# A change to a kernel

A Trainium2 kernel in Tile for eight cores. Each change is traced through the code before it is run; then its result is given, and at the end why.

## The inputs

From the reference program:

~~~python
kernel_name = 'mk_adj_ffn_d1_adj_r2_0e735d'
~~~

The reference program's inputs, by name, type and shape, before any split over the cores:

~~~text
x: bfloat16 [32, 256, 128]
adj: bfloat16 [256, 256]
L0_gnn_Wg0: bfloat16 [128, 128]
L0_gnn_bg0: bfloat16 [128]
L0_gnn_Wg1: bfloat16 [128, 128]
L0_gnn_bg1: bfloat16 [128]
L0_gnn_Wih: bfloat16 [4, 512, 128]
L0_gnn_Whh: bfloat16 [4, 512, 128]
L0_gnn_bih: bfloat16 [4, 512]
L0_gnn_bhh: bfloat16 [4, 512]
L0_ffn_router_w: bfloat16 [32, 128]
L0_ffn_router_b: bfloat16 [32]
L0_ffn_W1: bfloat16 [32, 128, 32]
L0_ffn_b1: bfloat16 [32, 32]
L0_ffn_W2: bfloat16 [32, 32, 128]
L0_ffn_b2: bfloat16 [32, 128]
~~~

## The kernel

This version passes the check below.

~~~python
from concourse import mybir
import concourse.bass as bass
F = mybir.ActivationFunctionType
ALU = mybir.AluOpType
f32 = mybir.dt.float32
bf = mybir.dt.bfloat16
f16 = mybir.dt.float16
u32 = mybir.dt.uint32
EPS = 1e-5
BIG = 1e30
NB = 4
T = 256
D = 128
def input_shard_spec():
    return {"x": (("core_a", "core_b", "hbm"), None, None)}
def kernel(tc, ins, outs):
    nc = tc.nc
    v, a, g, pe = nc.vector, nc.scalar, nc.gpsimd, nc.tensor
    out = outs[0]
    P = "L0_gnn_"
    Q = "L0_ffn_"
    x = ins["x"]
    with (
        tc.tile_pool(name="const", bufs=1) as cp,
        tc.tile_pool(name="work", bufs=2) as wp,
        tc.tile_pool(name="psum", bufs=1, space=bass.MemoryType.PSUM) as pp,
        tc.tile_pool(name="psumg", bufs=1, space=bass.MemoryType.PSUM) as pg,
    ):
        def ps(n="ps", tag="ga", bufs=4, dt=f32):
            return pp.tile([128, 512 if dt == f32 else 1024], dt, tag=tag, name=n, bufs=bufs)
        rot = [0]
        def psw(n="pw", dt=f32):
            rot[0] ^= 1
            return ps(n, ("fs", "po")[rot[0]], 1, dt)
        def psg(b, n="gates"):
            return pg.tile([128, 512], f32, tag=f"g{b}", name=n, offset=2048 * b)
        def psg2(q, n="gates2"):
            return pg.tile([128, 4, 256], f32, tag=f"gg{q}", name=n, offset=4096 * q)
        def psh(n="pk", dt=f32):
            return ps(n, "fh", 2, dt)
        X = cp.tile([128, NB, 2, D], bf, name="X")
        X2 = cp.tile([128, 2, 4, D], bf, name="X2")
        adjn = cp.tile([128, 2, T], bf, name="adjn")
        Wg0 = cp.tile([128, D], bf, name="Wg0")
        Wg1 = cp.tile([128, D], bf, name="Wg1")
        bg0b = cp.tile([128, D], bf, name="bg0b")
        bg1b = cp.tile([128, D], bf, name="bg1b")
        Wih = cp.tile([128, 4, 4, D], bf, name="Wih")
        Whh = cp.tile([128, 3, 4, D], bf, name="Whh")
        BT = cp.tile([128, 4, D], bf, name="BT")
        rw = cp.tile([32, D], bf, name="rw")
        rbb = cp.tile([128, 32], bf, name="rbb")
        W1 = cp.tile([128, 32, 32], bf, name="W1")
        W2 = cp.tile([128, 8, D], bf, name="W2")
        E = cp.tile([128, 32, 32], bf, name="E")
        B2 = cp.tile([128, D], bf, name="B2")
        identb = cp.tile([128, 128], bf, name="identb")
        identh = cp.tile([128, 128], f16, name="identh")
        J = cp.tile([128, 128], bf, name="J")
        ones = cp.tile([128, 128], bf, name="ones")
        half = cp.tile([128, 2], f32, name="half")
        iota = cp.tile([128, 32], f32, name="iota")
        warm = cp.tile([128, 1], f32, name="warm")
        wz = cp.tile([128, 512], bf, name="wz")
        xv = x.rearrange("b (p t) d -> p b t d", t=2)
        wihv = ins[P + "Wih"].rearrange("s (p r) h -> p s r h", r=4)
        whhv = ins[P + "Whh"][1:4].rearrange("s (p r) h -> p s r h", r=4)
        def ld(dst, src_):
            nc.sync.dma_start(out=dst, in_=src_)
        ld(X[:, 0:1], xv[:, 0:1])
        a.dma_start(out=adjn[:], in_=ins["adj"][:, :].rearrange("(c p) s -> p c s", p=128))
        ld(X[:, 1:2], xv[:, 1:2])
        ld(X[:, 2:4], xv[:, 2:4])
        v.memset(ones[:], 1.0)
        v.memset(half[:, 0:1], 0.5)
        v.memset(half[:, 1:2], -0.5)
        v.memset(wz[:], 0.0)
        a.activation(warm[:], half[:, 0:1], F.Sigmoid)
        g.affine_select(identb[:], ones[:], pattern=[[1, 128]], compare_op=ALU.is_equal, fill=0.0, base=0, channel_multiplier=-1)
        v.memset(BT[:], 0.0)
        ld(Wg0[:], ins[P + "Wg0"][:, :])
        ld(bg0b[:], ins[P + "bg0"][None, :].to_broadcast([128, D]))
        ld(Wg1[:], ins[P + "Wg1"][:, :])
        ld(bg1b[:], ins[P + "bg1"][None, :].to_broadcast([128, D]))
        ld(Wih[:, 0:1], wihv[:, 0:1])
        ld(BT[0:128:32, :, :], ins[P + "bih"].rearrange("s (q h) -> q s h", q=4))
        ld(BT[1:128:32, :, :], ins[P + "bhh"].rearrange("s (q h) -> q s h", q=4))
        ld(Wih[:, 1:2], wihv[:, 1:2])
        ld(Whh[:, 0:1], whhv[:, 0:1])
        ld(Wih[:, 2:4], wihv[:, 2:4])
        ld(Whh[:, 1:3], whhv[:, 1:3])
        ld(W1[:], ins[Q + "W1"].rearrange("e d j -> d e j"))
        ld(rw[:], ins[Q + "router_w"][:, :])
        ld(rbb[:], ins[Q + "router_b"][None, :].to_broadcast([128, 32]))
        ld(X2[:], x.rearrange("(q b) (w r) d -> (b w) q r d", q=2, r=4))
        ld(W2[:], ins[Q + "W2"].rearrange("e j d -> (e j) d").rearrange("(k p) d -> p k d", p=128))
        slot_q = [1, 0, 3, 2]
        IND = {}
        def mkind(N):
            IND[N] = cp.tile([128, 4 * N], bf, name=f"ind{N}")
            g.memset(IND[N][:], 0.0)
            for s_ in range(4):
                q = slot_q[s_]
                r_ = g.memset(IND[N][32 * q:32 * q + 32, s_ * N:(s_ + 1) * N], 1.0)
            return r_
        XN = cp.tile([128, NB, 2, D], f16, name="XN")
        adjT = cp.tile([128, 2, T], bf, name="adjT")
        RS = cp.tile([128, T], f16, name="RS")
        JWg0 = cp.tile([128, D], f16, name="JWg0")
        WihT = cp.tile([128, 4, 4, D], bf, name="WihT")
        WhhT = cp.tile([128, 3, 4, D], bf, name="WhhT")
        HG = cp.tile([128, NB, T], f16, name="HG")
        marks = {}
        sts = [cp.tile([128, 2, 6], f32, name=f"st{b}") for b in range(NB)]
        mvs = [cp.tile([128, 2, 2], f32, name=f"mv{b}") for b in range(NB)]
        ves = [cp.tile([128, 2], f32, name=f"ve{b}") for b in range(NB)]
        rss = [cp.tile([128, 2], f32, name=f"rs{b}") for b in range(NB)]
        zs = [cp.tile([128, T], f16, name=f"zs{b}") for b in range(NB)]
        h1s = [cp.tile([128, T], f16, name=f"h1s{b}") for b in range(NB)]
        us = [cp.tile([128, 2, D], f16, name=f"us{b}") for b in range(NB)]
        pt_ = {}
        def wtrans(src_, dst, s, eng, mk=None):
            if mk is not None:
                with tc.issue_after(mk["pe"].ins), tc.issue_after(mk["v"].ins):
                    return wtrans(src_, dst, s, eng)
            pw = psw("pw", bf)
            for r in range(4):
                pe.transpose(pw[:, r * D:(r + 1) * D], src_[:, s, r, :], identb[:])
            o = dst[:, s].rearrange("k q (h r) -> k q h r", r=4)
            i = pw[:, 0:4 * D].rearrange("k (r q h) -> k q h r", r=4, q=4)
            if eng is a:
                a.activation(o, i, F.Copy)
            else:
                v.tensor_copy(o, i)
        def stats(b):
            for t in range(2):
                v.bn_stats(out=sts[b][:, t, :], in_=X[:, b, t, :])
            for t in range(2):
                v.bn_aggr(out=mvs[b][:, t, :], in_=sts[b][:, t, :])
            v.tensor_scalar(out=ves[b][:], in0=mvs[b][:, :, 1], scalar1=EPS, scalar2=None, op0=ALU.add)
            return g.tensor_tensor(out=rss[b][:], in0=ves[b][:], in1=half[:, 1:2].to_broadcast([128, 2]), op=ALU.pow)
        def xnorm(b, eng):
            for t in range(2):
                if eng is a:
                    a.activation(XN[:, b, t, :], X[:, b, t, :], F.Copy, scale=rss[b][:, t:t + 1])
                else:
                    v.tensor_scalar(out=XN[:, b, t, :], in0=X[:, b, t, :], scalar1=rss[b][:, t:t + 1], scalar2=None, op0=ALU.mult)
        def evac(eng, o, i, relu=False):
            if eng is a:
                return a.activation(o, i, F.Relu if relu else F.Copy)
            if relu:
                return v.tensor_scalar(out=o, in0=i, scalar1=0.0, scalar2=None, op0=ALU.max)
            return v.tensor_copy(o, i)
        def fill(o):
            pe.matmul(o, lhsT=ones[:], rhs=wz[:, 0:o.shape[-1]], start=True, stop=True)
        def zmm(b, n):
            z = pt_["z", b] = psh("z")
            for _ in range(n):
                fill(z[:, 256:512])
            for t in range(2):
                pe.matmul(z[:, 0:T], lhsT=XN[:, b, t, :], rhs=adjT[:, t, :], start=(t == 0), stop=(t == 1))
        def h1a(b):
            h1 = pt_["h1", b] = psg(b, "h1")
            pe.matmul(h1[:, 0:T], lhsT=bg0b[:], rhs=RS[:], start=True, stop=False)
        def h1b(b):
            pe.matmul(pt_["h1", b][:, 0:T], lhsT=JWg0[:], rhs=zs[b][:], start=False, stop=True)
        def umm(b):
            u = pt_["u", b] = psh("u")
            for t in range(2):
                pe.matmul(u[:, t * D:(t + 1) * D], lhsT=h1s[b][:, t::2], rhs=Wg1[:], start=True, stop=True)
        def h2a(b):
            h2 = pt_["h2", b] = psg(b, "h2")
            pe.matmul(h2[:, 0:T], lhsT=bg1b[:], rhs=RS[:], start=True, stop=False)
        def h2b(b):
            for t in range(2):
                marks["pe"] = pe.matmul(pt_["h2", b][:, 0:T], lhsT=us[b][:, t, :], rhs=adjT[:, t, :], start=False, stop=(t == 1))
        def ez(b, eng):
            evac(eng, zs[b][:], pt_["z", b][:, 0:T])
        def eh1(b, eng):
            evac(eng, h1s[b][:], pt_["h1", b][:, 0:T], True)
        def eu(b, eng):
            marks["v" if eng is v else "a"] = evac(eng, us[b][:], pt_["u", b][:, 0:2 * D].rearrange("p (t d) -> p t d", t=2))
        def eh2(b, eng):
            marks["v" if eng is v else "a"] = evac(eng, HG[:, b, :], pt_["h2", b][:, 0:T], True)
        ET = mybir.EngineType
        with tc.manual_schedule(engines={ET.PE, ET.DVE, ET.Activation, ET.Pool}):
            wps = psw("wps")
            for i in range(5):
                fill(wps[:])
            stats(0)
            v.tensor_scalar(out=J[:], in0=identb[:], scalar1=1.0 / 128, scalar2=None, op0=ALU.subtract)
            pt = psw("pt_adj", bf)
            for t in range(2):
                for c in range(2):
                    pe.transpose(pt[:, t * T + c * 128:t * T + c * 128 + 128], adjn[:, c, t::2], identb[:])
            a.activation(adjT[:], pt[:, 0:2 * T].rearrange("p (t s) -> p t s", t=2), F.Copy)
            stats(1)
            mkind(128)
            wps = psw("wps2")
            fill(wps[:])
            pj = psw("pj")
            pe.matmul(pj[:, 0:D], lhsT=J[:], rhs=Wg0[:], start=True, stop=True)
            prs = psw("prs")
            for t in range(2):
                pe.matmul(prs[:, 0:T], lhsT=ones[:], rhs=adjT[:, t, :], start=(t == 0), stop=(t == 1))
            a.activation(RS[:], prs[:, 0:T], F.Copy, scale=1.0 / 128)
            a.activation(JWg0[:], pj[:, 0:D], F.Copy)
            xnorm(0, v)
            stats(2)
            zmm(0, 0)
            xnorm(1, v)
            pow_ = stats(3)
            h1a(0)
            ez(0, a)
            zmm(1, 2)
            h1b(0)
            xnorm(2, v)
            xnorm(3, v)
            eh1(0, a)
            ez(1, a)
            h1a(1)
            umm(0)
            h1b(1)
            h2a(0)
            eu(0, a)
            zmm(2, 1)
            wtrans(Wih, WihT, 0, v)
            h2b(0)
            ez(2, v)
            eh1(1, a)
            umm(1)
            h2a(1)
            h1a(2)
            eh2(0, a)
            h1b(2)
            zmm(3, 0)
            eu(1, a)
            eh1(2, v)
            h2b(1)
            ez(3, v)
            umm(2)
            h2a(2)
            h1a(3)
            eh2(1, a)
            h1b(3)
            eu(2, v)
            h2b(2)
            eh1(3, v)
            umm(3)
            h2a(3)
            eh2(2, v)
            eu(3, v)
            h2b(3)
            eh2(3, v)
        v.tensor_copy(identh[:], identb[:])
        hP = [cp.tile([128, 2 * T], f16, name=f"hP{q}") for q in range(2)]
        h4 = [cp.tile([128, 128], f16, name=f"h4_{q}") for q in range(2)]
        Cst, Hst, cnt = {}, {}, {}
        def lstm_step(b, p, N, nw, xin, hout, first, last, ck, alt=False):
            nm = f"{b}_{p}{cnt.setdefault((b, p), 0)}"
            cnt[b, p] += 1
            off = 1 if first else 0
            pt = psh("gates") if alt else psg(b)
            pe.matmul(pt[:, 0:(4 - off) * N], lhsT=BT[:, p - 1, :], rhs=IND[N][:, off * N:4 * N], start=True, stop=False)
            for s in range(off, 4):
                o = (s - off) * N
                marks["pe"] = pe.matmul(pt[:, o:o + nw], lhsT=WihT[:, p - 1, slot_q[s], :], rhs=xin, start=False, stop=first and s == 3)
            if not first:
                for s in range(4):
                    o = s * N
                    marks["pe"] = pe.matmul(pt[:, o:o + nw], lhsT=WhhT[:, p - 2, slot_q[s], :], rhs=Hst[ck][:, 0:nw], start=False, stop=s == 3)
            S = wp.tile([128, 3 * 128], f16, tag=f"S{b}", name="S" + nm)
            if first:
                CG = wp.tile([128, 2 * 128], f16, tag=f"CG{b}", name="CG")
            else:
                CG = Cst[ck]
            a.activation(CG[:, N:2 * N], pt[:, (3 - off) * N:(4 - off) * N], F.Tanh)
            a.activation(S[:, off * N:3 * N], pt[:, 0:(3 - off) * N], F.Sigmoid)
            cn = wp.tile([128, 2 * 128], f16, tag=f"CG{b}", name="c" + nm)
            if first:
                marks["v"] = v.tensor_tensor(out=cn[:, 0:N], in0=S[:, N:2 * N], in1=CG[:, N:2 * N], op=ALU.mult)
            else:
                pr_ = wp.tile([128, 2 * 128], f16, tag=f"pr{b}", name="pr" + nm)
                v.tensor_tensor(out=pr_[:, 0:2 * N], in0=S[:, 0:2 * N], in1=CG[:, 0:2 * N], op=ALU.mult)
                marks["v"] = v.tensor_tensor(out=cn[:, 0:N], in0=pr_[:, 0:N], in1=pr_[:, N:2 * N], op=ALU.add)
            tcn = wp.tile([128, 128], f16, tag=f"tc{b}", name="tc" + nm)
            a.activation(tcn[:, 0:N], cn[:, 0:N], F.Tanh)
            if last:
                v.tensor_tensor(out=hout, in0=S[:, 2 * N:2 * N + nw], in1=tcn[:, 0:nw], op=ALU.mult)
            else:
                hs = wp.tile([128, 128], f16, tag=f"hs{b}", name="hs" + nm)
                v.tensor_tensor(out=hs[:, 0:N], in0=S[:, 2 * N:3 * N], in1=tcn[:, 0:N], op=ALU.mult)
                Hst[ck] = hs
                Cst[ck] = cn
        def pair_step(q, p, t):
            first, last = t == 0, t == p - 1
            N = 170 if p == 3 else 128
            nm = f"{q}p_{p}{t}"
            off = 1 if first else 0
            hv = hP[q][:].rearrange("h (b n) -> h b n", b=2)
            nw = 256 // p
            hv = hv[:, :, 0:nw * p].rearrange("h b (w p) -> h p b w", p=p)
            xin = hv[:, t]
            hout = h4[q][:] if p == 4 else hv[:, p - 1]
            b2 = lambda ap: ap.rearrange("h (b w) -> h b w", b=2)
            if p == 3:
                gt = psg2(q)
                slots = [gt[:, s_, 0:N] for s_ in range(4)]
                banks = ((0, 1), (2, 3))
            else:
                gt = psg(2 * q + t % 2, "gates")[:].rearrange("p (s n) -> p s n", s=4)
                slots = [gt[:, s_, :] for s_ in range(4)]
                banks = ((0, 1, 2, 3),)
            for bk in banks:
                ss = [s_ for s_ in bk if s_ >= off]
                pe.matmul(gt[:, ss[0]:ss[-1] + 1, 0:N], lhsT=BT[:, p - 1, :], rhs=IND[N][:].rearrange("k (s n) -> k s n", s=4)[:, ss[0]:ss[-1] + 1, :], start=True, stop=False)
                for s_ in ss:
                    marks["pe"] = pe.matmul(b2(slots[s_]), lhsT=WihT[:, p - 1, slot_q[s_], :], rhs=xin, start=False, stop=first and s_ == ss[-1])
            if not first:
                for bk in reversed(banks):
                    for s_ in bk:
                        marks["pe"] = pe.matmul(slots[s_], lhsT=WhhT[:, p - 2, slot_q[s_], :], rhs=Hst[nmq(q)], start=False, stop=s_ == bk[-1])
            S = wp.tile([128, 3, N], f16, tag=f"SP{q}", name="S" + nm)
            if first:
                CG = wp.tile([128, 2 * N], f16, tag=f"CGP{q}", name="CG" + nm)
            else:
                CG = Cst[nmq(q)]
            a.activation(CG[:, N:2 * N], slots[3], F.Tanh)
            a.activation(S[:, off:3, :], gt[:, off:3, 0:N], F.Sigmoid)
            cn = wp.tile([128, 2 * N], f16, tag=f"CGP{q}", name="c" + nm)
            if first:
                marks["v"] = v.tensor_tensor(out=cn[:, 0:N], in0=S[:, 1, :], in1=CG[:, N:2 * N], op=ALU.mult)
            else:
                pr_ = wp.tile([128, 2 * N], f16, tag=f"prP{q}", name="pr" + nm)
                v.tensor_tensor(out=pr_[:], in0=S[:, 0:2, :].rearrange("p s n -> p (s n)"), in1=CG[:], op=ALU.mult)
                marks["v"] = v.tensor_tensor(out=cn[:, 0:N], in0=pr_[:, 0:N], in1=pr_[:, N:2 * N], op=ALU.add)
            tcn = wp.tile([128, N], f16, tag=f"tcP{q}", name="tc" + nm)
            a.activation(tcn[:], cn[:, 0:N], F.Tanh)
            if last:
                if p == 4:
                    v.tensor_tensor(out=hout, in0=S[:, 2, :], in1=tcn[:], op=ALU.mult)
                else:
                    v.tensor_tensor(out=hout, in0=b2(S[:, 2, :]), in1=b2(tcn[:]), op=ALU.mult)
            else:
                hs = wp.tile([128, N], f16, tag=f"hsP{q}", name="hs" + nm)
                v.tensor_tensor(out=hs[:], in0=S[:, 2, :], in1=tcn[:], op=ALU.mult)
                Hst[nmq(q)] = hs[:]
                Cst[nmq(q)] = cn
        def nmq(q):
            return ("pair", q)
        def both2(p, t):
            for q in range(2):
                pair_step(q, p, t)
        def hb(b):
            return hP[b // 2][:, (b % 2) * T:(b % 2 + 1) * T]
        def stage(q, p, N, nw, t):
            for b in (2 * q, 2 * q + 1):
                hv = hb(b)[:, 0:nw * p].rearrange("h (w p) -> h p w", p=p)
                last = t == p - 1
                ho = h4[q][:, (b % 2) * 64:(b % 2) * 64 + 64] if p == 4 else hv[:, p - 1, :]
                lstm_step(b, p, N, nw, hv[:, t, :], ho, t == 0, last, b)
        def stage1(q):
            for hf in range(2):
                for b in (2 * q, 2 * q + 1):
                    sl = slice(hf * 128, hf * 128 + 128)
                    lstm_step(b, 1, 128, 128, HG[:, b, sl], hb(b)[:, sl], True, True, b, alt=hf == 1)
        def both(p, N, nw, t):
            for q in range(2):
                stage(q, p, N, nw, t)
        for hf in range(2):
            for b in range(NB):
                sl = slice(hf * 128, hf * 128 + 128)
                lstm_step(b, 1, 128, 128, HG[:, b, sl], hb(b)[:, sl], True, True, b)
            if hf == 0:
                m0 = dict(marks)
        wtrans(Wih, WihT, 1, v, m0)
        wtrans(Whh, WhhT, 0, v, m0)
        with tc.issue_after(pow_.ins):
            mkind(170)
        both(2, 128, 128, 0)
        m1 = dict(marks)
        wtrans(Wih, WihT, 2, v, m1)
        both(2, 128, 128, 1)
        m1 = dict(marks)
        wtrans(Whh, WhhT, 1, v, m1)
        xT = [cp.tile([128, 4, 128], bf, name=f"xT{q}") for q in range(2)]
        Qts = [cp.tile([128, 4, 128], f16, name=f"Qt{q}") for q in range(2)]
        with tc.issue_after(pow_.ins):
            g.iota(iota[:], pattern=[[1, 32]], base=0, channel_multiplier=0, allow_small_or_imprecise_dtypes=True)
            g.memset(E[:], 0.0)
            g.memset(E[0:32], -BIG)
            g.memset(B2[:], 0.0)
            for q in range(2):
                g.memset(Qts[q][:], 0.0)
            nc.sync.dma_start(out=E[32:64], in_=ins[Q + "b1"][None, :, :].to_broadcast([32, 32, 32]))
            nc.sync.dma_start(out=B2[32:64], in_=ins[Q + "b2"][:, :])
            g.affine_select(E[0:32], E[0:32], pattern=[[1, 32], [0, 32]], compare_op=ALU.is_equal, fill=0.0, base=0, channel_multiplier=-1)
            g.affine_select(E[32:64], E[32:64], pattern=[[1, 32], [0, 32]], compare_op=ALU.is_equal, fill=0.0, base=0, channel_multiplier=-1)
        both2(3, 0)
        m2 = dict(marks)
        wtrans(Wih, WihT, 3, v, m2)
        with tc.issue_after(m2["pe"].ins), tc.issue_after(m2["v"].ins):
            for q in range(2):
                pxt = psh("pxt", bf)
                for r in range(4):
                    pe.transpose(pxt[:, r * 128:(r + 1) * 128], X2[:, q, r, :], identb[:])
                v.tensor_copy(xT[q][:], pxt[:, 0:512].rearrange("p (r n) -> p r n", r=4))
            W1c = cp.tile([128, 1024], bf, name="W1c")
            for i in range(2):
                pw1 = psh("pw1")
                pe.matmul(pw1[:], lhsT=J[:], rhs=W1[:].rearrange("p e j -> p (e j)")[:, i * 512:(i + 1) * 512], start=True, stop=True)
                a.activation(W1c[:, i * 512:(i + 1) * 512], pw1[:], F.Copy)
            RT = cp.tile([128, 32], bf, name="RT")
            Rc = cp.tile([128, 32], f16, name="Rc")
            prw = psw("prw", bf)
            pe.transpose(prw[:, 0:32], rw[:], identb[0:32, 0:32])
            v.tensor_copy(RT[:], prw[:, 0:32])
            prc = psw("prc")
            pe.matmul(prc[:, 0:32], lhsT=J[:], rhs=RT[:], start=True, stop=True)
            v.tensor_copy(Rc[:], prc[:, 0:32])
        both2(3, 1)
        m2 = dict(marks)
        wtrans(Whh, WhhT, 2, v, m2)
        both2(3, 2)
        every = [[cp.tile([128, 8, 2, D], bf, name=f"every{q}_{i}") for i in range(2)] for q in range(2)]
        ov = out.rearrange("(R q b) (w r) d -> q (b w) R r d", q=2, b=2, r=4)
        Ef = E[:].rearrange("p e j -> p (e j)")
        st_ = {}
        RR = ((0, 1), (2,), (3,))
        mines = {}
        with tc.collective(replica_groups=[list(range(8))], shared_outs=[e[:] for q in every for e in q], sems=6) as cc:
            def front(q, rr, pstag):
                nr, r0 = len(rr), rr[0]
                N = nr * 128
                n = f"_{q}{r0}"
                tail = nr == 1
                fs = ps("fs", pstag, 1) if isinstance(pstag, str) else psg(pstag, "fs")
                src_ = [h4[q][:] if r == 3 else hP[q][:, r::4] for r in rr]
                for i in range(nr):
                    pe.matmul(fs[:, i * 128:(i + 1) * 128], lhsT=src_[i], rhs=identh[:], start=True, stop=True)
                x1T = cp.tile([128, nr, 128], f16, name="x1T" + n)
                if tail:
                    v.tensor_tensor(out=x1T[:, 0, :], in0=xT[q][:, 3, :], in1=h4[q][:], op=ALU.add)
                else:
                    g.tensor_tensor(out=x1T[:], in0=xT[q][:, 0:nr, :], in1=hP[q][:].rearrange("h (n r) -> h r n", r=4)[:, 0:nr, :], op=ALU.add)
                x1 = cp.tile([128, nr, 128], f32, name="x1" + n)
                v.tensor_tensor(out=x1[:], in0=X2[:, q, r0:r0 + nr, :], in1=fs[:, 0:N].rearrange("p (r n) -> p r n", r=nr), op=ALU.add)
                st = cp.tile([128, nr, 6], f32, name="st" + n)
                mv = cp.tile([128, nr, 2], f32, name="mv" + n)
                ve = cp.tile([128, nr], f32, name="ve" + n)
                sd = cp.tile([128, nr], f32, name="sd" + n)
                rs = cp.tile([128, nr], f32, name="rs" + n)
                for i in range(nr):
                    v.bn_stats(out=st[:, i, :], in_=x1[:, i, :])
                for i in range(nr):
                    v.bn_aggr(out=mv[:, i, :], in_=st[:, i, :])
                v.tensor_scalar(out=ve[:], in0=mv[:, :, 1], scalar1=EPS, scalar2=None, op0=ALU.add)
                g.tensor_tensor(out=sd[:], in0=ve[:], in1=half[:, 0:1].to_broadcast([128, nr]), op=ALU.pow)
                pl = fs[:, 384:384 + 32 * nr]
                for i in range(nr):
                    pe.matmul(pl[:, i * 32:(i + 1) * 32], lhsT=x1T[:, i, :], rhs=Rc[:], start=True, stop=True)
                L = cp.tile([128, nr, 32], f32, name="L" + n)
                m8 = cp.tile([128, nr, 8], f32, name="m8" + n)
                i8 = cp.tile([128, nr, 8], u32, name="i8" + n)
                if tail:
                    v.scalar_tensor_tensor(out=L[:, 0, :], in0=rbb[:], scalar=sd[:, 0:1], in1=pl, op0=ALU.mult, op1=ALU.add)
                else:
                    v.tensor_tensor(out=L[:], in0=rbb[:][:, None, :].to_broadcast([128, nr, 32]), in1=sd[:][:, :, None].to_broadcast([128, nr, 32]), op=ALU.mult)
                    v.tensor_tensor(out=L[:], in0=L[:], in1=pl.rearrange("p (r e) -> p r e", r=nr), op=ALU.add)
                for i in range(nr):
                    v.max(m8[:, i, :], L[:, i, :])
                for i in range(nr):
                    v.max_index(i8[:, i, :], m8[:, i, :], L[:, i, :])
                Qt = Qts[q][:, r0:r0 + nr, :]
                v.tensor_tensor(out=Qt[:, :, 0:32], in0=iota[:][:, None, :].to_broadcast([128, nr, 32]), in1=i8[:, :, 0:1].to_broadcast([128, nr, 32]), op=ALU.not_equal)
                v.scalar_tensor_tensor(out=Qt[:, :, 32:64], in0=Qt[:, :, 0:32], scalar=0.0, in1=sd[:][:, :, None].to_broadcast([128, nr, 32]), op0=ALU.is_equal, op1=ALU.mult)
                v.reciprocal(rs[:], sd[:])
                for i in range(nr):
                    pe.matmul(fs[:, i * 128:(i + 1) * 128], lhsT=Qt[:, i, :], rhs=identh[:], start=True, stop=True)
                QT = cp.tile([128, nr, 128], f16, name="QT" + n)
                evac(a if tail else v, QT[:], fs[:, 0:N].rearrange("p (r n) -> p r n", r=nr))
                for i, r in enumerate(rr):
                    st_[q, r] = (x1[:, i, :], x1T[:, i, :], QT[:, i, :], rs[:, i:i + 1])
            def back(q, r, htags, potag):
                x1, x1T, QT, rs = st_[q, r]
                hm = wp.tile([128, 8, 128], bf, tag="hm", name=f"hm_{q}{r}", bufs=3)
                for j in range(2):
                    pk = psh("pk") if htags is None else psg(htags[j], "pk")
                    for k in range(4):
                        kk = 4 * j + k
                        pe.matmul(pk[:, k * 128:(k + 1) * 128], lhsT=W1c[:, kk * 128:(kk + 1) * 128], rhs=x1T, start=(k == 0), stop=False)
                    for k in range(4):
                        kk = 4 * j + k
                        pe.matmul(pk[:, k * 128:(k + 1) * 128], lhsT=Ef[:, kk * 128:(kk + 1) * 128], rhs=QT, start=False, stop=(k == 3))
                    evac((a, v)[j], hm[:, 4 * j:4 * j + 4, :], pk[:].rearrange("p (k n) -> p k n", k=4), True)
                po = ps("po", potag, 1)[:, 0:128]
                pe.matmul(po, lhsT=QT, rhs=B2[:], start=True, stop=False)
                for k in range(8):
                    pe.matmul(po, lhsT=hm[:, k, :], rhs=W2[:, k, :], start=False, stop=(k == 7))
                y = wp.tile([128, 128], f32, tag="y", name=f"y_{q}{r}")
                a.activation(y[:], po, F.Relu, scale=rs)
                i = (0, 0, 1, 2)[r]
                if (q, i) not in mines:
                    mines[q, i] = cp.tile([128, len(RR[i]), D], bf, name=f"mine{q}{i}")
                m = mines[q, i]
                v.tensor_tensor(out=m[:, r - RR[i][0], :], in0=x1, in1=y[:], op=ALU.add)
                if r == RR[i][-1]:
                    s = cc.sems[q * 3 + i]
                    ev = every[q][r // 2]
                    dst = ev[:] if i == 0 else ev[:, :, r - 2:r - 1, :]
                    inc = cc.remote_dma_broadcast_einops(dst, m[:], remote_sem=s, repeat="R p r f -> S p R r f")
                    cc.wait_inc(s, inc, acquire=[dst])
                if r in (1, 3):
                    nc.sync.dma_start(out=ov[q][:, :, r - 1:r + 1, :], in_=every[q][r // 2][:])
            front(0, (0, 1, 2), "fs")
            both2(4, 0)
            front(1, (0, 1, 2), "fs")
            for t in range(1, 4):
                both2(4, t)
            front(0, (3,), 0)
            front(1, (3,), 2)
            back(0, 0, None, "po")
            back(0, 1, None, "po")
            back(0, 2, None, "po")
            back(0, 3, (1, 3), "fs")
            back(1, 0, None, "po")
            back(1, 1, (0, 2), "fs")
            back(1, 2, (1, 3), "po")
            back(1, 3, None, "fs")
~~~

## The check

Each version is built for the chip and then run in the instruction-level simulator with its race detector on. The run must end, and the outputs must be finite and agree with the reference within bounds. A version can fail by a data race, a semaphore race, a deadlock, NaN or inf, wrong values, a read of memory that it has not written, or a refusal by the build. The simulator fills memory that was never written with NaN and refuses most reads of bytes that still belong to an earlier tile. Tile gives a tile its slot at its first write; tiles of one tag take their slots in the order in which the code first writes them, while other ready work may be reordered; a deadlock over slots is found when the kernel is built.

## Change 1, to the kernel above

~~~diff
--- before.py
+++ after.py
@@ -63,8 +63,8 @@
         warm = cp.tile([128, 1], f32, name="warm")
         wz = cp.tile([128, 512], bf, name="wz")
         xv = x.rearrange("b (p t) d -> p b t d", t=2)
-        wihv = ins[P + "Wih"].rearrange("s (p r) h -> p s r h", r=4)
-        whhv = ins[P + "Whh"][1:4].rearrange("s (p r) h -> p s r h", r=4)
+        wihv = ins[P + "Wih"].rearrange("s (r p) h -> p s r h", r=4)
+        whhv = ins[P + "Whh"][1:4].rearrange("s (r p) h -> p s r h", r=4)
         def ld(dst, src_):
             nc.sync.dma_start(out=dst, in_=src_)
         ld(X[:, 0:1], xv[:, 0:1])
@@ -126,12 +126,9 @@
             pw = psw("pw", bf)
             for r in range(4):
                 pe.transpose(pw[:, r * D:(r + 1) * D], src_[:, s, r, :], identb[:])
-            o = dst[:, s].rearrange("k q (h r) -> k q h r", r=4)
-            i = pw[:, 0:4 * D].rearrange("k (r q h) -> k q h r", r=4, q=4)
-            if eng is a:
-                a.activation(o, i, F.Copy)
-            else:
-                v.tensor_copy(o, i)
+            evac(eng, dst[:, s].rearrange("k r n -> k (r n)"), pw[:, 0:4 * D])
+        def gw(wt, s, q):
+            return wt[:, s, q, :]
         def stats(b):
             for t in range(2):
                 v.bn_stats(out=sts[b][:, t, :], in_=X[:, b, t, :])
@@ -264,11 +261,11 @@
             pe.matmul(pt[:, 0:(4 - off) * N], lhsT=BT[:, p - 1, :], rhs=IND[N][:, off * N:4 * N], start=True, stop=False)
             for s in range(off, 4):
                 o = (s - off) * N
-                marks["pe"] = pe.matmul(pt[:, o:o + nw], lhsT=WihT[:, p - 1, slot_q[s], :], rhs=xin, start=False, stop=first and s == 3)
+                marks["pe"] = pe.matmul(pt[:, o:o + nw], lhsT=gw(WihT, p - 1, slot_q[s]), rhs=xin, start=False, stop=first and s == 3)
             if not first:
                 for s in range(4):
                     o = s * N
-                    marks["pe"] = pe.matmul(pt[:, o:o + nw], lhsT=WhhT[:, p - 2, slot_q[s], :], rhs=Hst[ck][:, 0:nw], start=False, stop=s == 3)
+                    marks["pe"] = pe.matmul(pt[:, o:o + nw], lhsT=gw(WhhT, p - 2, slot_q[s]), rhs=Hst[ck][:, 0:nw], start=False, stop=s == 3)
             S = wp.tile([128, 3 * 128], f16, tag=f"S{b}", name="S" + nm)
             if first:
                 CG = wp.tile([128, 2 * 128], f16, tag=f"CG{b}", name="CG")
@@ -315,11 +312,11 @@
                 ss = [s_ for s_ in bk if s_ >= off]
                 pe.matmul(gt[:, ss[0]:ss[-1] + 1, 0:N], lhsT=BT[:, p - 1, :], rhs=IND[N][:].rearrange("k (s n) -> k s n", s=4)[:, ss[0]:ss[-1] + 1, :], start=True, stop=False)
                 for s_ in ss:
-                    marks["pe"] = pe.matmul(b2(slots[s_]), lhsT=WihT[:, p - 1, slot_q[s_], :], rhs=xin, start=False, stop=first and s_ == ss[-1])
+                    marks["pe"] = pe.matmul(b2(slots[s_]), lhsT=gw(WihT, p - 1, slot_q[s_]), rhs=xin, start=False, stop=first and s_ == ss[-1])
             if not first:
                 for bk in reversed(banks):
                     for s_ in bk:
-                        marks["pe"] = pe.matmul(slots[s_], lhsT=WhhT[:, p - 2, slot_q[s_], :], rhs=Hst[nmq(q)], start=False, stop=s_ == bk[-1])
+                        marks["pe"] = pe.matmul(slots[s_], lhsT=gw(WhhT, p - 2, slot_q[s_]), rhs=Hst[nmq(q)], start=False, stop=s_ == bk[-1])
             S = wp.tile([128, 3, N], f16, tag=f"SP{q}", name="S" + nm)
             if first:
                 CG = wp.tile([128, 2 * N], f16, tag=f"CGP{q}", name="CG" + nm)
@@ -367,22 +364,23 @@
         def both(p, N, nw, t):
             for q in range(2):
                 stage(q, p, N, nw, t)
+        pm = []
         for hf in range(2):
             for b in range(NB):
                 sl = slice(hf * 128, hf * 128 + 128)
                 lstm_step(b, 1, 128, 128, HG[:, b, sl], hb(b)[:, sl], True, True, b)
-            if hf == 0:
-                m0 = dict(marks)
-        wtrans(Wih, WihT, 1, v, m0)
-        wtrans(Whh, WhhT, 0, v, m0)
+                pm.append(dict(marks))
+        wtrans(Wih, WihT, 1, v, pm[1])
+        wtrans(Whh, WhhT, 0, v, pm[3])
+        both(2, 128, 128, 0)
+        pm.append(dict(marks))
         with tc.issue_after(pow_.ins):
             mkind(170)
-        both(2, 128, 128, 0)
-        m1 = dict(marks)
-        wtrans(Wih, WihT, 2, v, m1)
         both(2, 128, 128, 1)
-        m1 = dict(marks)
-        wtrans(Whh, WhhT, 1, v, m1)
+        wtrans(Wih, WihT, 2, v, pm[5])
+        wtrans(Whh, WhhT, 1, v, pm[6])
+        wtrans(Wih, WihT, 3, v, pm[7])
+        wtrans(Whh, WhhT, 2, v, pm[7])
         xT = [cp.tile([128, 4, 128], bf, name=f"xT{q}") for q in range(2)]
         Qts = [cp.tile([128, 4, 128], f16, name=f"Qt{q}") for q in range(2)]
         with tc.issue_after(pow_.ins):
@@ -396,10 +394,7 @@
             nc.sync.dma_start(out=B2[32:64], in_=ins[Q + "b2"][:, :])
             g.affine_select(E[0:32], E[0:32], pattern=[[1, 32], [0, 32]], compare_op=ALU.is_equal, fill=0.0, base=0, channel_multiplier=-1)
             g.affine_select(E[32:64], E[32:64], pattern=[[1, 32], [0, 32]], compare_op=ALU.is_equal, fill=0.0, base=0, channel_multiplier=-1)
-        both2(3, 0)
-        m2 = dict(marks)
-        wtrans(Wih, WihT, 3, v, m2)
-        with tc.issue_after(m2["pe"].ins), tc.issue_after(m2["v"].ins):
+        with tc.issue_after(pm[8]["pe"].ins), tc.issue_after(pm[8]["v"].ins):
             for q in range(2):
                 pxt = psh("pxt", bf)
                 for r in range(4):
@@ -409,7 +404,7 @@
             for i in range(2):
                 pw1 = psh("pw1")
                 pe.matmul(pw1[:], lhsT=J[:], rhs=W1[:].rearrange("p e j -> p (e j)")[:, i * 512:(i + 1) * 512], start=True, stop=True)
-                a.activation(W1c[:, i * 512:(i + 1) * 512], pw1[:], F.Copy)
+                v.tensor_copy(W1c[:, i * 512:(i + 1) * 512], pw1[:])
             RT = cp.tile([128, 32], bf, name="RT")
             Rc = cp.tile([128, 32], f16, name="Rc")
             prw = psw("prw", bf)
@@ -418,18 +413,17 @@
             prc = psw("prc")
             pe.matmul(prc[:, 0:32], lhsT=J[:], rhs=RT[:], start=True, stop=True)
             v.tensor_copy(Rc[:], prc[:, 0:32])
-        both2(3, 1)
-        m2 = dict(marks)
-        wtrans(Whh, WhhT, 2, v, m2)
-        both2(3, 2)
+        for t in range(3):
+            both2(3, t)
         every = [[cp.tile([128, 8, 2, D], bf, name=f"every{q}_{i}") for i in range(2)] for q in range(2)]
         ov = out.rearrange("(R q b) (w r) d -> q (b w) R r d", q=2, b=2, r=4)
         Ef = E[:].rearrange("p e j -> p (e j)")
-        st_ = {}
+        st_, hms = {}, {}
         RR = ((0, 1), (2,), (3,))
         mines = {}
         with tc.collective(replica_groups=[list(range(8))], shared_outs=[e[:] for q in every for e in q], sems=6) as cc:
-            def front(q, rr, pstag):
+            fr = {}
+            def f1(q, rr, pstag):
                 nr, r0 = len(rr), rr[0]
                 N = nr * 128
                 n = f"_{q}{r0}"
@@ -459,6 +453,13 @@
                 pl = fs[:, 384:384 + 32 * nr]
                 for i in range(nr):
                     pe.matmul(pl[:, i * 32:(i + 1) * 32], lhsT=x1T[:, i, :], rhs=Rc[:], start=True, stop=True)
+                fr[q, r0] = (fs, sd, rs, pl, x1, x1T)
+            def f2(q, rr):
+                nr, r0 = len(rr), rr[0]
+                N = nr * 128
+                n = f"_{q}{r0}"
+                tail = nr == 1
+                fs, sd, rs, pl, x1, x1T = fr[q, r0]
                 L = cp.tile([128, nr, 32], f32, name="L" + n)
                 m8 = cp.tile([128, nr, 8], f32, name="m8" + n)
                 i8 = cp.tile([128, nr, 8], u32, name="i8" + n)
@@ -475,15 +476,16 @@
                 v.tensor_tensor(out=Qt[:, :, 0:32], in0=iota[:][:, None, :].to_broadcast([128, nr, 32]), in1=i8[:, :, 0:1].to_broadcast([128, nr, 32]), op=ALU.not_equal)
                 v.scalar_tensor_tensor(out=Qt[:, :, 32:64], in0=Qt[:, :, 0:32], scalar=0.0, in1=sd[:][:, :, None].to_broadcast([128, nr, 32]), op0=ALU.is_equal, op1=ALU.mult)
                 v.reciprocal(rs[:], sd[:])
-                for i in range(nr):
-                    pe.matmul(fs[:, i * 128:(i + 1) * 128], lhsT=Qt[:, i, :], rhs=identh[:], start=True, stop=True)
+                fh_ = fs[:].bitcast(f16)
+                for i in range(nr):
+                    pe.transpose(fh_[:, i * 128:(i + 1) * 128], Qt[:, i, :], identh[:])
                 QT = cp.tile([128, nr, 128], f16, name="QT" + n)
-                evac(a if tail else v, QT[:], fs[:, 0:N].rearrange("p (r n) -> p r n", r=nr))
+                evac(a if tail else v, QT[:], fh_[:, 0:N].rearrange("p (r n) -> p r n", r=nr))
                 for i, r in enumerate(rr):
                     st_[q, r] = (x1[:, i, :], x1T[:, i, :], QT[:, i, :], rs[:, i:i + 1])
-            def back(q, r, htags, potag):
+            def hid(q, r, htags):
                 x1, x1T, QT, rs = st_[q, r]
-                hm = wp.tile([128, 8, 128], bf, tag="hm", name=f"hm_{q}{r}", bufs=3)
+                hm = hms[q, r] = wp.tile([128, 8, 128], bf, tag="hm", name=f"hm_{q}{r}", bufs=3)
                 for j in range(2):
                     pk = psh("pk") if htags is None else psg(htags[j], "pk")
                     for k in range(4):
@@ -493,7 +495,10 @@
                         kk = 4 * j + k
                         pe.matmul(pk[:, k * 128:(k + 1) * 128], lhsT=Ef[:, kk * 128:(kk + 1) * 128], rhs=QT, start=False, stop=(k == 3))
                     evac((a, v)[j], hm[:, 4 * j:4 * j + 4, :], pk[:].rearrange("p (k n) -> p k n", k=4), True)
-                po = ps("po", potag, 1)[:, 0:128]
+            def w2(q, r, potag):
+                x1, x1T, QT, rs = st_[q, r]
+                hm = hms[q, r]
+                po = (ps("po", potag, 1) if isinstance(potag, str) else psg(potag, "po"))[:, 0:128]
                 pe.matmul(po, lhsT=QT, rhs=B2[:], start=True, stop=False)
                 for k in range(8):
                     pe.matmul(po, lhsT=hm[:, k, :], rhs=W2[:, k, :], start=False, stop=(k == 7))
@@ -512,18 +517,32 @@
                     cc.wait_inc(s, inc, acquire=[dst])
                 if r in (1, 3):
                     nc.sync.dma_start(out=ov[q][:, :, r - 1:r + 1, :], in_=every[q][r // 2][:])
-            front(0, (0, 1, 2), "fs")
+            G = (0, 1, 2)
+            f1(0, G, "fs")
             both2(4, 0)
-            front(1, (0, 1, 2), "fs")
-            for t in range(1, 4):
-                both2(4, t)
-            front(0, (3,), 0)
-            front(1, (3,), 2)
-            back(0, 0, None, "po")
-            back(0, 1, None, "po")
-            back(0, 2, None, "po")
-            back(0, 3, (1, 3), "fs")
-            back(1, 0, None, "po")
-            back(1, 1, (0, 2), "fs")
-            back(1, 2, (1, 3), "po")
-            back(1, 3, None, "fs")
+            f2(0, G)
+            both2(4, 1)
+            f1(1, G, "fs")
+            both2(4, 2)
+            f2(1, G)
+            both2(4, 3)
+            for r in range(2):
+                hid(0, r, None)
+                w2(0, r, "po")
+            with tc.manual_schedule(engines={ET.PE}):
+                hid(0, 2, None)
+                f1(0, (3,), "fs")
+                hid(1, 0, (1, 3))
+                w2(0, 2, "po")
+                f1(1, (3,), 0)
+                hid(1, 1, None)
+                f2(0, (3,))
+                w2(1, 0, 2)
+                hid(1, 2, (1, 3))
+                f2(1, (3,))
+                w2(1, 1, "po")
+                hid(0, 3, None)
+                w2(1, 2, 2)
+                hid(1, 3, (1, 3))
+                w2(0, 3, "po")
+                w2(1, 3, 2)
~~~

### Trace

1. Hunks in order.
- `wihv`/`whhv`: row split `(p r)` becomes `(r p)`; touches the loads of `Wih`, `Whh`.
- `wtrans`: permuting copy becomes a flat `evac`; `gw` is added and used in `lstm_step` and `pair_step`.
- Stage 1 and p=2: the list `pm` replaces `m0`, `m1`, `m2`; all weight transposes come before p=3; `mkind(170)` follows the first p=2 step. Tags `fs`, `po`.
- `xT`/`W1c`/`Rc` block: gated by `pm[8]`; the `W1c` copy goes to VectorE.
- `front` splits into `f1`/`f2`; the `QT` product becomes an f16 transpose through a bitcast of `fs`.
- `back` splits into `hid`/`w2`; `po` may be a `psg` bank.
- Tail: new interleaving, the last part under `manual_schedule(engines={ET.PE})`. Tags `fs`, `po`, `fh`, `g0`–`g3`, `hm`.

2. Layout of the weights. Old: row 4p+r sat at (p, r), and with p = 32q+h' the row was 128q+4h'+r, hence the permuting copy. New: `Wih[p, s, r, :]` is row 128r+p. Transposing `src_[:, s, r, :]` puts h on partitions and p on columns r*128..r*128+127 of `pw`. The flat copy gives `dst[k, s, r, n]` = W[s, 128r+n, k]. For r=1, n=5 that is row 133, gate 1, unit 5; the old formula gives 128+4*1+1 = 133 at column 5. `gw(wt, s, q)` reads the same index as `WihT[:, s, q, :]`. The biases in `BT` are split by gate `(q h)`, so they still agree. Values are equal.

3. Legality of the load. Source strides are p:128, r:16384, s:65536; s equals 4r, so s and r can fold into one dim. Destination dim 0 is the partition and the last dim is a contiguous run of 128 bf16, 256 bytes. The loads lose contiguity, which affects speed only.

4. Indices of `pm`. Two halves by four batches append entries 0 to 7; `pm.append` after `both(2, 128, 128, 0)` makes entry 8. Used: 1, 3, 5, 6, 7, 7, 8, all present. Each has `"pe"`, and `"v"` is set both by `eh2(3, v)` and by every step. Every marked instruction is traced before the block that depends on it, so the extra NoSync edges point backwards and cannot by themselves close a cycle.

5. Are the transposed weights written before use? `both(2,..,0)` reads `WihT` 1: written by the `pm[1]` call. `both(2,..,1)` reads `WhhT` 0: the `pm[3]` call. p=3 reads `WihT` 2 and `WhhT` 1; p=4 reads `WihT` 3 and `WhhT` 2; all four calls stand before `for t in range(3)`. `IND[170]` is first read in p=3, after `mkind(170)`. p=2 uses `IND[128]` from the early `mkind(128)`. All reads have earlier writers.

6. `W1c` on VectorE: one PSUM fp32 input, bf16 SBUF output; the later `hid` matmuls read it as a tracked tile. Closed.

7. Does `f2` find all names? `fr[q, r0]` carries `fs, sd, rs, pl, x1, x1T`; `nr, r0, N, n, tail` are recomputed. `rs` is allocated in `f1` and first written by `v.reciprocal(rs[:], sd[:])` in `f2`, before `w2` uses it. `st`, `mv`, `ve` stay inside `f1`. Every `f2` call follows its `f1`.

8. Is the f16 transpose right? `fs` holds 512 fp32, so `fh_` is 1024 f16. For nr=3 the outputs are f16 columns 0–383, bytes 0–767; `pl` is fp32 columns 384–479, bytes 1536–1919, so they are disjoint. Input `Qt[:, i, :]`, identity and output are all f16. The Trainium skill's PSUM page says transposes write the input dtype uncast, and that 2-byte elements land at their own address when each run is even and starts on a 4-byte boundary: 128 elements, starts 0, 256, 512 bytes, which fits. The bits a transpose clears matter only to an open accumulation; every matmul into `fs` has `start=True, stop=True`. `evac` reads exactly f16 columns 0:N, all written. `Qts` columns 64–127 come from `g.memset`, so no NaN enters. `x1` and `L` read the same tile and are traced earlier, so bank tracking orders PE behind them. Values match the former identity product.

9. Does moving `f1(1, G)` past p=4 steps change `hP`? For p=4 `hout = h4[q][:]`, so `hP` is only read. Columns `r::4` for r=0,1,2 are final after p=3. Same data.

10. Tag `fs`, one slot: `f1(0,G)` … `f2(0,G)`, then `f1(1,G)` … `f2(1,G)`, then `f1(0,(3,))` … `f2(0,(3,))`. No other `fs` tile lies inside a pair, and all `psw` users come earlier. Each holder's last reader precedes the next first write in code.

11. Tag `g0`: p=4 t=2 of q=0, then `f1(1,(3,),0)` until `f2(1,(3,))`; nothing else asks for it. `g2`: p=4 t=2 of q=1, then `w2(1,0)`, `w2(1,2)`, `w2(1,3)`, each freed by its `y` activation. `g1`/`g3`: p=4 t=3, then `hid(1,0)`, `hid(1,2)`, `hid(1,3)`, each freed by `evac`. `po`: `w2(0,0)`, `(0,1)`, `(0,2)`, `(1,1)`, `(0,3)`, one after another. Can `gg` collide? The p=4 `g` tiles depend on p=3 results, as does all after them.

12. Does the fixed PE order lock on `hm`, three slots? Order: (0,0), (0,1), (0,2), (1,0), (1,1), (1,2), (0,3), (1,3). Fourth (1,0) needs `w2(0,0)`, done before the block. Fifth needs `w2(0,1)`, likewise. Sixth (1,2) needs `w2(0,2)`, issued after `hid(1,0)` and before. Seventh (0,3) needs `w2(1,0)`, issued before `hid(1,2)`. Eighth (1,3) needs `w2(1,1)`, issued before `hid(0,3)`. Every release precedes its demand.

13. PE waits inside the block. `f1(0,(3,))` needs `x1T` from VectorE, made of `xT` and `h4`, with no later PE work behind it. `f2(0,(3,))` needs `Qt`, fed by the `pl` matmul earlier in PE order. `hid(0,3)` and `hid(1,3)` follow both `f2` tails, so `st_[0,3]` and `st_[1,3]` exist. `fh` with two slots is freed by evacuations on ACT and VectorE. No cycle appears.

14. Collective. `w2` order makes sends (0,0), (0,1), (1,0), (1,1), (0,2), (1,2) in `q,i` terms; each uses its own `cc.sems[q * 3 + i]`, once. `w2(1,0)` precedes `w2(1,1)`, so `mine10` is full before its send. r=2 precedes r=3 for each q, so the `every[q][1]` store follows both acquires. The order is identical on all cores. The bodies of `tc.collective` and `manual_schedule` are not printed.

15. Weighing: no fault was found. The riskiest new access is the f16 transpose into the bitcast `fs` bank, closed by `fh_[:, i * 128:(i + 1) * 128]` with matching dtypes and even aligned runs; next is the fixed PE order, closed by the `hm` count in step 12. The remaining doubt is the builder's handling of a PE-only manual block inside a collective. The forecast is a pass.

Verdict before the run: it passes the check (chance of passing: 82 in 100).

### Result

The version passed the check.

## Why change 1 passed

A near version read memory that it had not written, or went out of bounds:

~~~text
concourse.bass_interp.WorkerFailure: Worker process crashed during simulation: 1 (exit code 1), 2 (exit code 1), 3 (exit code 1), 4 (exit code 1), 5 (exit code 1), 6 (exit code 1), 7 (exit code 1), 8 (exit code 1)
Worker 1 raised RuntimeError: Attempt to read data for sbuf tensor WihT_161 (id: 34) accessed memory that's uninitialized
(The other workers' errors are in this exception's `raised`, and on stderr.)
~~~

From that version to this one:

~~~diff
--- before.py
+++ after.py
@@ -371,8 +371,8 @@
                 lstm_step(b, 1, 128, 128, HG[:, b, sl], hb(b)[:, sl], True, True, b)
                 pm.append(dict(marks))
+        wtrans(Wih, WihT, 1, v, pm[1])
+        wtrans(Whh, WhhT, 0, v, pm[3])
         both(2, 128, 128, 0)
         pm.append(dict(marks))
-        wtrans(Wih, WihT, 1, v, pm[1])
-        wtrans(Whh, WhhT, 0, v, pm[3])
         with tc.issue_after(pow_.ins):
             mkind(170)
~~~

The easiest place to break was the position of the second weight batch relative to the first p=2 step. `both(2, 128, 128, 0)` runs `lstm_step` with p=2, whose matmul takes `gw(WihT, p - 1, slot_q[s])`, so it reads `WihT[:, 1]`. The only writer of that slice is `wtrans(Wih, WihT, 1, v, pm[1])`, through `evac(eng, dst[:, s]...)`.

Tile derives dependencies from the code as traced: a read is ordered behind writes that stand before it, and a writer that comes later is only a write after a read. This version prints the `wtrans` call above `both(2, 128, 128, 0)`, so each matmul waits for the copy.

The near version has the two `wtrans` lines below that step. There the matmul reads a slice not yet written, and the message names its tile: `WihT_161`, "memory that's uninitialized". `WhhT[:, 0]` is first read one step later, in `both(2, 128, 128, 1)`, so its call was early enough in either place.

The deciding rule, trace order as dependency order, comes from the code and the two runs, not from a skill page. `pm[1]` and `pm[3]` add only NoSync edges to earlier instructions and could not repair the order.

On a chip. No chip run of this version is shown, and a pass in the simulator leaves that open.

The trace in hindsight. The forecast was right. Step 5 decided it: it asks who writes `WihT` 1 before `both(2,..,0)` reads it and names the `pm[1]` call, exactly the order the near version lacks.

Step 14's list of sends is right: with `i = (0, 0, 1, 2)[r]` and sends only at r = 1, 2, 3, the `w2` order gives (0,0), (0,1), (1,0), (1,1), (0,2), (1,2). Step 11's reason about `gg` does not hold for the first write of a p=4 `g` tile: that matmul takes `lhsT=BT[:, p - 1, :]` and `IND[N]`, neither of which is a p=3 result, so the data alone does not keep it behind the `gg` tile at the same offset. The pass shows that no collision followed.

Step 15 left open how the builder handles the PE-only `manual_schedule` inside the collective, whose body is not printed; the pass settles that it builds and runs here.

To carry over. When weight preparation is moved among unrolled steps, find for each slice the first step that reads it and check that its writer stands earlier in the code; `issue_after` edges to older instructions do not supply that order.
